# A change to a kernel

A Trainium2 kernel in raw Bass. Each change is traced through the code before it is run; then its result is given, and at the end why.

## The inputs

From the reference program:

~~~python
kernel_name = 'mk_gnn_preln_d4_gnn_r16_9c8155'
~~~

The reference program's inputs, by name, type and shape:

~~~text
x: float32 [3125, 64]
src: int32 [100000]
dst: int32 [100000]
edge_attr_64: float32 [100000, 64]
L0_gnn_W: float32 [8, 64, 64]
L0_gnn_a: float32 [8, 128, 1]
L0_gnn_merge_kernel: float32 [512, 64]
L1_gnn_w1_l: float32 [64, 64]
L1_gnn_b1: float32 [64]
L1_gnn_w1_r: float32 [64, 64]
L1_gnn_w2_l: float32 [64, 64]
L1_gnn_b2: float32 [64]
L1_gnn_w2_r: float32 [64, 64]
L2_gnn_W: float32 [64, 128]
L2_gnn_b: float32 [64]
L3_gnn_W_att: float32 [64, 512]
L3_gnn_att_src: float32 [8, 64]
L3_gnn_att_dst: float32 [8, 64]
L3_gnn_bias_att: float32 [64]
L3_gnn_W1: float32 [64, 128]
L3_gnn_b1: float32 [128]
L3_gnn_W2: float32 [128, 64]
L3_gnn_b2: float32 [64]
L3_gnn_ln1_g: float32 [64]
L3_gnn_ln1_b: float32 [64]
L3_gnn_ln2_g: float32 [64]
L3_gnn_ln2_b: float32 [64]
~~~

## The kernel

This version passes the check below. Parts that the changes do not touch are left out, as marked.

~~~python
from contextlib import ExitStack
import concourse.bass as bass
from concourse import mybir
from concourse.bass import OrderedEngineSet
F32 = mybir.dt.float32
BF16 = mybir.dt.bfloat16
F16 = mybir.dt.float16
I32 = mybir.dt.int32
ALU = mybir.AluOpType
ACT = mybir.ActivationFunctionType
AX = mybir.AxisListType
N, E, F, H = 3125, 100000, 64, 8
P = 125
W = N // P
T = 4
SLOTS = 4
U = 8
G = E // (P * T)
LANES = 128
GROUP = LANES * T
G0 = -(-E // GROUP)
# ... lines 22 to 31 left out
C = -(-E // LANES)
REST = E - (LANES - 1) * C
PADS = LANES * C - E
# ... lines 35 to 51 left out
J = 16
# ... lines 53 to 55 left out
STEPS = 4
PART = 64
# ... lines 58 to 63 left out
def load_group(nc, steps, k):
    _, values = nc.values_load_multi_w_load_instructions(
        steps.group[0:1, bass.ds(k, 1)], engines=[mybir.EngineType.SP], min_val=0, max_val=G0 - 1,
# ... lines 67 to 75 left out
def rounds(nc, eng, step, load=None, steps=K, u=U):
    last = steps // u - 1
# ... lines 78 to 86 left out
    with nc.Fori(1, last, 1, engines=OrderedEngineSet([eng.engine]), hint_back_edge=True) as q:
        one_round(q)
    one_round(last)
def load_windows(nc, engine, steps, first):
    _, values = nc.values_load_multi_w_load_instructions(
        steps.window[0:1, bass.ds(first + PAD, U)], engines=[engine], min_val=0, max_val=W - 1,
        skip_runtime_bounds_check_because="order_edges counts the windows, from 0 to W - 1")
    return values
def early(q, j, n=SLOTS):
    return isinstance(q, int) and q == 0 and j < n
def uses(q, j):
    return q * (U // SLOTS) + j // SLOTS
def after(q, j, n=1, count=Q):
# ... lines 100 to 102 left out
def before(q, j):
    if early(q, j, 1):
        return None
    return (q, j - 1) if j else (q - 1, U - 1)
def over(ap, shape):
    return ap.to_broadcast(list(shape))
# ... lines 109 to 121 left out
class Scope:
# ... lines 123 to 126 left out
    def sb(self, name, shape, dt=F32):
        return self.stack.enter_context(self.nc.sbuf_tensor(f"{self.tag}_{name}", shape, dt))
    def ps(self, name, shape=(128, 512)):
        return self.stack.enter_context(self.nc.psum_tensor(f"{self.tag}_{name}", list(shape), F32))
# ... lines 131 to 134 left out
    def pool_dma_sems(self, name, n):
        return [self.stack.enter_context(self.nc.semaphore(f"{self.tag}_{name}{i}")) for i in range(n)]
class StepSems:
    NAMES = ("rel_ready", "hot_ready", "turned", "turned_copied", "near_ready", "z_ready", "leaky_ready", "less_max",
             "score_ready", "att_ready", "msg_ready", "sums_ready", "acc_ready", "zeroed", "gather_go", "load_go")
# ... lines 140 to 145 left out
    def begin(self, gathers):
# ... lines 147 to 152 left out
        if gathers:
            self.base += 16 * T * K // SLOTS
        return base
def pack_windows(v, own, windows, moves, weights, words_f, words):
# ... lines 157 to 160 left out
        last = v.memset(weights[:, i:i + 1], float(2 ** (FIELD + i - 1) if i else 1))
    own(last)
    own(v.tensor_tensor(moves, moves, over(weights.unsqueeze(1), tuple(moves.shape)), ALU.mult))
# ... lines 164 to 167 left out
        self.nc, self.engine, self.kind, self.words, self.count, self.last = nc, engine, kind, words, count, -1
    def window(self, k):
        assert k == self.last + 1
        self.last = k
# ... lines 172 to 188 left out
        return self.engine.snap(place).with_bounds(min_val=0, max_val=ring - 1)
# ... lines 190 to 193 left out
def layer_norm(nc, own, s, x, y, relu=True):
# ... lines 195 to 197 left out
    own(v.tensor_tensor(s.cen[:, :, :], x, over(s.mean[:, :].unsqueeze(2), (P, W, F)), ALU.subtract))
# ... lines 199 to 208 left out
    own(v.tensor_tensor(y, s.cen[:, :, :], over(s.var[:, :].unsqueeze(2), (P, W, F)), ALU.mult))
# ... lines 210 to 221 left out
def set_up(nc, m, io):
    with ExitStack() as stack:
# ... lines 224 to 228 left out
        blank, pad_records = s.sem("blank"), s.sb("pad_records", [TILE, (G0 * GROUP - E - PADS) // TILE, 2], I32)
        block = stack.enter_context(nc.Block())
        @block.sync
        def _(sp):
            loads = [
                (m.x[:, :, :], io["x"].rearrange("(w p) f -> p w f", p=P)),
                (m.last_key[:, :], io["dst"].rearrange("(j p e) -> p j e", p=100, e=P * T)[:, :, P * T - 1]),
# ... lines 236 to 241 left out
            for run, edges in ((m.src_run, io["src"]), (m.dst_run, io["dst"])):
                for lo, hi in ((0, WIDE), (WIDE, LANES - 1)):
                    loads.append((run[lo:hi, :], edges[lo * C:hi * C].rearrange("(p c) -> p c", c=C)))
                loads.append((run[LANES - 1:LANES, 0:REST], edges[E - REST:E].rearrange("(p c) -> p c", p=1)))
            for out, in_ in loads:
                sp.dma_start(out, in_, allow_slow_non_contiguous=in_.shape[0] == 100).then_inc(loaded, 16)
            rows = m.records[E + PADS:G0 * GROUP, :].rearrange("(p c) a -> p c a", p=TILE)
# ... lines 249 to 251 left out
        def _(pool):
# ... lines 253 to 258 left out
            own(g.memset(m.ident[:, :], 0.0))
            own(g.affine_select(out=m.ident[:, :], in_=m.ident[:, :], compare_op=ALU.not_equal, fill=1.0,
# ... lines 261 to 268 left out
        def _(dve):
# ... lines 270 to 278 left out
            nc.vector.tensor_scalar(m.edge_iota[:, :], group_ints[:, :], float(GROUP), float(GROUP - 1), ALU.mult, ALU.add)
def plan_steps(nc, own, s, m, steps=K):
    v = nc.vector
    own(v.tensor_tensor(s.finish[:, :], s.last_window[:, :], m.group_iota[:, :], ALU.add))
    for j in range(2):
        own(v.tensor_scalar(s.done[:, j, 0:steps], m.step_iota[0:100, 0:steps], s.finish[:, j:j + 1], None, ALU.is_gt))
def order_edges(nc, m):
    with ExitStack() as stack:
# ... lines 287 to 294 left out
        key = s.sb("key", [LANES, C])
        win = s.sb("win", [LANES, C])
        mask = s.sb("mask", [LANES, C])
        one = s.sb("one", [LANES, C])
        count = s.sb("count", [LANES, W, C])
        place = s.sb("place", [LANES, C])
        totals = s.sb("totals", [LANES, W])
        base = s.sb("base", [128, W])
        cum = s.sb("cum", [128, W])
        code = s.sb("code", [LANES, C, 2])
# ... lines 305 to 308 left out
        ps = s.ps("sums")
        ps2 = s.ps("before")
        block = stack.enter_context(nc.Block())
        def finish_steps(dve, own, table, n):
# ... lines 313 to 316 left out
            own(v.tensor_scalar(table.first_node[:, :], table.window_f[:, :], float(P), None, ALU.mult))
# ... lines 318 to 339 left out
        def _(dve):
# ... lines 341 to 344 left out
            own(v.tensor_tensor(fine_flags[:, :, :], over(last_key[:, :].unsqueeze(2), (100, 2, V - 1)),
                                over(fine_bounds[0:100, :].unsqueeze(1), (100, 2, V - 1)), ALU.is_ge))
# ... lines 347 to 373 left out
            own(v.tensor_tensor_scan(cum[0:LANES, :], one[:, 0:W], ps[0:LANES, 0:W], 0.0, ALU.mult, ALU.add))
            own(v.tensor_tensor(base[0:LANES, :], cum[0:LANES, :], ps[0:LANES, 0:W], ALU.subtract))
            own(v.tensor_tensor(base[0:LANES, :], base[0:LANES, :], ps2[0:LANES, 0:W], ALU.add))
            v.tensor_tensor(base[0:LANES, :], base[0:LANES, :], totals[:, :], ALU.subtract).then_inc(base_ready, 1)
# ... lines 378 to 392 left out
            own(v.tensor_tensor(flags[:, :, :], over(m.edge_iota[:, :].unsqueeze(2), (100, 2, W - 1)),
                                over(cum[0:100, 0:W - 1].unsqueeze(1), (100, 2, W - 1)), ALU.is_ge))
# ... lines 395 to 399 left out
        def _(pe):
            def add_up(n, steps=K):
                pe.wait_ge(to_pe, n)
                nc.tensor.matmul(ps[:, 0:steps], m.ones[0:100, :], s.done[:, 0, 0:steps], start=True, stop=False)
                nc.tensor.matmul(ps[:, 0:steps], m.ones[0:100, :], s.done[:, 1, 0:steps], start=False,
# ... lines 405 to 407 left out
            nc.tensor.matmul(ps[0:LANES, 0:W], m.ones[:, :], totals[:, :], start=True, stop=True)
            nc.tensor.matmul(ps2[0:LANES, 0:W], m.upto[:, :], totals[:, :], start=True,
# ... lines 410 to 412 left out
        def _(act):
            act.wait_ge(base_ready, 1)
            for w in range(W):
                nc.scalar.activation(count[:, w, :], count[:, w, :], ACT.Identity, bias=base[0:LANES, w:w + 1]).then_inc(based, 1)
        @block.sync
        def _(sp):
            sp.wait_ge(coded, 1)
            sp.dma_start(m.codes[:, :].rearrange("(p c) a -> p c a", p=LANES), code[:, :, :]).then_inc(codes_written, 16)
            sp.wait_ge(codes_written, 16)
def scatter_and_tables(nc, m):
    with ExitStack() as stack:
        s = Scope(nc, stack, "l0tab", m.shared)
        slot_place = [s.sb(f"place{i}", [LANES, BATCH], I32) for i in range(2)]
        slot_record = [s.sb(f"record{i}", [LANES, BATCH, 2], I32) for i in range(2)]
# ... lines 427 to 431 left out
        def _(pool):
            def half(i, b, n=BATCH):
                if not (isinstance(i, int) and i == 0):
                    pool.wait_ge(sent[b], 16 * BATCH * i)
                nc.gpsimd.tensor_copy(slot_place[b][:, 0:n], m.place[:, bass.ds(BATCH * (2 * i + b), n)])
                nc.gpsimd.tensor_copy(slot_record[b][:, 0:n, :],
                                      m.record[:, bass.ds(BATCH * (2 * i + b), n), :]).then_inc(staged, 1)
                pool.wait_ge(staged, 2 * i + b + 1)
                pool.sem_inc(go, 1)
                for t in range(n):
                    pool.indirect_dma_start(
                        m.records[:, :], bass.IndirectOffsetOnAxis(ap=slot_place[b][:, t:t + 1], axis=0),
# ... lines 444 to 456 left out
class Count:
    def __init__(self, nc, s, m):
        self.nc, self.m = nc, m
        self.codes = [s.sb(f"codes{i}", [P, T, 2]) for i in range(DEEP)]
        self.pair_hot = [s.sb(f"pair_hot{i}", [P, T, CW], BF16) for i in range(2)]
        self.src_hot = [s.sb(f"src_hot{i}", [P, T, P], BF16) for i in range(2)]
        self.off = [s.sb(f"off{i}", [P, T, P]) for i in range(2)]
        self.off_ready, self.src_hot_ready = s.sem("off_ready"), s.sem("src_hot_ready")
        self.sum = [s.sb(f"sum{i}", [P, 2, CW // 2]) for i in range(DEEP)]
        self.ps = [s.ps(f"count_ps{i}", (128, 2, 512)) for i in range(2)]
# ... lines 467 to 472 left out
    def sp(self, sp):
        nc, m = self.nc, self.m
        def store(q, j, v):
            sp.wait_ge(self.sum_ready, UV * q + j + 1)
            sp.sem_inc(self.go, 1)
            sp.dma_start(m.counts[bass.ds(v, 1), :, :].rearrange("v i c -> i (v c)"),
                         self.sum[j % DEEP][:, :, :].rearrange("p a c -> p (a c)")).then_inc(self.sum_out[j % DEEP], 16)
        def step(q, j, values):
            k = UV * q + j
            g, place = values
            if not early(q, j, DEEP):
# ... lines 484 to 487 left out
            sp.dma_start(self.codes[j % DEEP][:, :, :],
                         m.codes[bass.ds(g * (P * T), P * T), :].rearrange("(p t) a -> p t a", t=T)
                         ).then_inc(self.codes_in[j % DEEP], 16)
            if not early(q, j, TRAIL):
# ... lines 492 to 496 left out
        rounds(nc, sp, step, load, steps=KV, u=UV)
# ... lines 498 to 502 left out
    def values(self, table, k, n, count=UV):
        _, values = self.nc.values_load_multi_w_load_instructions(
            table[0:1, bass.ds(k, count)], engines=[mybir.EngineType.SP], min_val=0, max_val=n - 1,
            skip_runtime_bounds_check_because="order_edges counts groups and windows within their bounds")
        return values
    def dve(self, dve):
        nc, m, v = self.nc, self.m, self.nc.vector
        def add(q, j):
            k, b = UV * q + j, j % 2
            dve.wait_ge(self.count_ready, k + 1)
            if early(q, j, 1):
# ... lines 514 to 516 left out
            if not early(q, j, DEEP):
                dve.wait_ge(self.sum_out[j % DEEP], 16 * self.uses(q, j))
            v.scalar_tensor_tensor(self.sum[j % DEEP][:, :, :], self.sum[(j - 1) % DEEP][:, :, :],
                                   m.fine.same[0:P, bass.ds(k, 1)], self.ps[b][0:P, :, 0:CW // 2],
                                   ALU.mult, ALU.add).then_inc(self.sum_ready, 1)
        def step(q, j):
            k, b = UV * q + j, j % 2
            dve.wait_ge(self.codes_in[j % DEEP], 16 * (self.uses(q, j) + 1))
            if not early(q, j, 2):
                dve.wait_ge(self.count_ready, k - 1)
            for t in range(T):
                last = v.tensor_scalar(self.pair_hot[b][:, t, :], m.code_iota[:, :], m.fine.first[0:P, bass.ds(k, 1)],
                                       self.codes[j % DEEP][:, t, 1:2], ALU.add, ALU.is_equal)
            last.then_inc(self.hot_ready, 1)
            if not early(q, j, 1):
                add(*((q, j - 1) if j else (q - 1, UV - 1)))
        rounds(nc, dve, step, steps=KV, u=UV)
        add(KV // UV - 1, UV - 1)
    def act(self, act):
        nc, m = self.nc, self.m
        def step(q, j):
            k, b = UV * q + j, j % 2
            act.wait_ge(self.codes_in[j % DEEP], 16 * (self.uses(q, j) + 1))
            for t in range(T):
# ... lines 541 to 543 left out
            if not early(q, j, 2):
# ... lines 545 to 548 left out
        rounds(nc, act, step, steps=KV, u=UV)
    def pe(self, pe):
        nc = self.nc
        def step(q, j):
# ... lines 553 to 555 left out
            if not early(q, j, 2):
                pe.wait_ge(self.sum_ready, k - 1)
            for t in range(T):
                for c in range(2):
                    last = nc.tensor.matmul(self.ps[b][0:P, c, 0:CW // 2], self.src_hot[b][:, t, :],
                                            self.pair_hot[b][:, t, c * (CW // 2):(c + 1) * (CW // 2)],
                                            start=(t == 0), stop=(t == T - 1))
            last.then_inc(self.count_ready, 1)
        rounds(nc, pe, step, steps=KV, u=UV)
class Tables:
# ... lines 566 to 579 left out
    def write(self, block, x, wt, at, table_score, count=None):
        nc, m, s = self.nc, self.m, self.s
        near = 1 - table_score
        @block.vector
        def _(dve):
# ... lines 585 to 592 left out
            own(v.tensor_copy(m.near[:, :, :], both[:, :, near, :]))
            own(v.tensor_copy(m.far[:, :, :], both[:, :, table_score, :]))
            v.tensor_copy(self.graph_rows[:, :, F:R], m.far[:, :, :]).then_inc(self.rows_ready, 1)
            split3(nc, own, s, m.near[:, :, :], [m.near_parts[:, :, i, 0:H] for i in range(3)])
# ... lines 597 to 599 left out
        def _(pe):
# ... lines 601 to 607 left out
            for c in range((W + 3) // 4):
                if c >= 2:
                    pe.wait_ge(self.copied, c - 1)
                for w in range(4 * c, min(4 * c + 4, W)):
                    o = (w % 4) * P
                    last = nc.tensor.transpose(self.ps_t[c % 2][0:F, o:o + P], m.h[:, w, :], m.ident[0:P, 0:P])
# ... lines 614 to 623 left out
        def _(act):
            norm_root(nc, act, s, 1)
            for c in range((W + 3) // 4):
                act.wait_ge(self.turned, c + 1)
                n = P * (min(4 * c + 4, W) - 4 * c)
                nc.scalar.activation(self.h_turned[:, 4 * c * P:4 * c * P + n], self.ps_t[c % 2][0:F, 0:n],
                                     ACT.Copy).then_inc(self.copied, 1)
            if count:
                count.act(act)
        @block.sync
        def _(sp):
            sp.wait_ge(self.rows_ready, 1)
            sp.dma_start(m.table[:, :].rearrange("(w p) c -> p w c", p=P),
                         self.graph_rows[:, :, :]).then_inc(self.written, 16)
            sp.wait_ge(self.written, 16)
            if count:
                count.sp(sp)
def attend(nc, m, tag, steps):
    with ExitStack() as stack:
# ... lines 643 to 649 stand in the diff
        score = [s.sb(f"score{i}", [LANES, T, H]) for i in range(2)]
        msg = [s.sb(f"msg{i}", [LANES, T, HF + H]) for i in range(2)]
        att = [x[:, :, HF:HF + H] for x in msg]
# ... lines 653 to 658 stand in the diff
         att_ready, msg_ready, sums_ready, acc_ready, zeroed, gather_go, load_go) = (m.sems.by_name[n] for n in m.sems.NAMES)
        block = stack.enter_context(nc.Block())
        @block.sync
        def _(sp):
            def load(q, j):
                k = U * q + j
                g = load_group(nc, steps, k)
                if not early(q, j):
                    sp.wait_ge(hot_ready, k - 3)
                    sp.sem_inc(load_go, 1)
                    sp.wait_ge(rows_in[j % SLOTS], 16 * T * uses(q, j))
                    sp.sem_inc(load_go, 1)
                sp.dma_start(pairs[j % SLOTS][:, :],
                             m.records[bass.ds(g * GROUP, GROUP), :].rearrange("(p t) c -> p (t c)", t=T)
                             ).then_inc(keys_in[j % SLOTS], 16)
            rounds(nc, sp, load)
        @block.gpsimd
        def _(pool):
            nc.gpsimd.memset(m.acc[:, :, :], 0.0).then_inc(zeroed, 1)
            def gather(q, j):
                k = U * q + j
                pool.wait_ge(keys_in[j % SLOTS], 16 * (uses(q, j) + 1))
                if not early(q, j):
                    pool.wait_ge(msg_ready, k - 3)
                pool.sem_inc(gather_go, 1)
                for t in range(T):
                    pool.indirect_dma_start(
                        rows[j % SLOTS][:, t, :], None, m.table[:, :],
                        bass.IndirectOffsetOnAxis(ap=pairs[j % SLOTS][:, 2 * t + 1:2 * t + 2], axis=0)).then_inc(rows_in[j % SLOTS], 16)
            rounds(nc, pool, gather)
        @block.vector
        def _(dve):
            v = nc.vector
            def one_hot(q, j):
                k = U * q + j
# ... lines 694 to 703 stand in the diff
                dve.wait_ge(near_ready, k + 1)
                dve.wait_ge(rows_in[j % SLOTS], 16 * T * (uses(q, j) + 1))
                near = near_ps[b][:, 0:T * H].rearrange("p (t c) -> p t c", t=T)
                v.tensor_tensor(z[b][:, :, :], near[:, :, 0:H], rows[j % SLOTS][:, :, F:R], ALU.add).then_inc(z_ready, 1)
                dve.wait_ge(z_ready, k + 1)
                v.scalar_tensor_tensor(z[b][:, :, :], z[b][:, :, :], 0.2, z[b][:, :, :], ALU.mult,
                                       ALU.max).then_inc(leaky_ready, 1)
                dve.wait_ge(leaky_ready, k + 1)
                if not early(q, j, 2):
                    dve.wait_ge(att_ready, k - 1)
                v.tensor_scalar(score[b][:, :, :], z[b][:, :, :], -2.0, 2.0, ALU.max, ALU.min).then_inc(score_ready, 1)
            def messages(q, j):
                k, b = U * q + j, j % 2
                dve.wait_ge(att_ready, k + 1)
# ... lines 718 to 724 stand in the diff
                if not early(q, j, 1):
                    dve.wait_ge(acc_ready, k)
                here = m.acc[:, bass.ds(w, 1), :].rearrange("p a (c f) -> p (a c) f", c=2)
                v.tensor_tensor(here, here, sum_ps[b][0:P, :, 0:HALF], ALU.add).then_inc(acc_ready, 1)
            def step(q, j, window_before):
                if after(q, j, 2):
                    one_hot(*after(q, j, 2))
                messages(q, j)
                if after(q, j, 1):
                    scores(*after(q, j, 1))
                if before(q, j):
                    accumulate(*before(q, j), window_before)
            dve.wait_ge(zeroed, 1)
            one_hot(0, 0)
            one_hot(0, 1)
            scores(0, 0)
            rounds(nc, dve, step, lambda q: load_windows(nc, mybir.EngineType.DVE, steps, U * q - 1))
            accumulate(Q - 1, U - 1, load_windows(nc, mybir.EngineType.DVE, steps, K - 1)[0])
        @block.tensor
        def _(pe):
            def turn(q, j):
                k, b = U * q + j, j % 2
                pe.wait_ge(hot_ready, k + 1)
                if not early(q, j, 2):
                    pe.wait_ge(turned_copied, k - 1)
                for t in range(T):
                    last = nc.tensor.transpose(turn_ps[b][0:P, t * LANES:(t + 1) * LANES], hot[j % SLOTS][:, t, :], m.ident[:, :])
                last.then_inc(turned, 1)
            def near(q, j, w):
                k, b = U * q + j, j % 2
                pe.wait_ge(turned_copied, k + 1)
                if not early(q, j, 2):
                    pe.wait_ge(score_ready, k - 1)
                for t in range(T):
                    for i in range(3):
                        last = nc.tensor.matmul(near_ps[b][:, t * H:(t + 1) * H],
                                                hot_turned[b][:, t * LANES:(t + 1) * LANES],
                                                m.near_parts[:, bass.ds(w, 1), i, 0:H].rearrange("p a c -> p (a c)"),
                                                start=(i == 0), stop=(i == 2))
                last.then_inc(near_ready, 1)
            def sums(q, j):
                k, b = U * q + j, j % 2
                pe.wait_ge(msg_ready, k + 1)
                if not early(q, j, 2):
                    pe.wait_ge(acc_ready, k - 1)
                for c in range(2):
                    for t in range(T):
                        last = nc.tensor.matmul(sum_ps[b][0:P, c, 0:HALF], hot[j % SLOTS][:, t, :],
                                                msg[b][:, t, c * HALF:(c + 1) * HALF], start=(t == 0), stop=(t == T - 1))
                last.then_inc(sums_ready, 1)
            def step(q, j, window_behind):
                if after(q, j, 1):
                    near(*after(q, j, 1), window_behind)
                if after(q, j, 2):
                    turn(*after(q, j, 2))
                sums(q, j)
            turn(0, 0)
            near(0, 0, load_windows(nc, mybir.EngineType.PE, steps, 0)[0])
            turn(0, 1)
            rounds(nc, pe, step, lambda q: load_windows(nc, mybir.EngineType.PE, steps, U * q + 1))
        @block.scalar
        def _(act):
            def copy(q, j):
                k, b = U * q + j, j % 2
                act.wait_ge(turned, k + 1)
                if not early(q, j, 2):
                    act.wait_ge(near_ready, k - 1)
                nc.scalar.activation(hot_turned[b][:, :], turn_ps[b][0:P, 0:GROUP], ACT.Copy).then_inc(turned_copied, 1)
            def exponential(q, j):
                k, b = U * q + j, j % 2
# ... lines 795 to 800 stand in the diff
                    copy(*after(q, j, 1))
                exponential(q, j)
            copy(0, 0)
            rounds(nc, act, step)
def count_sum(nc, m, tag, with_tiles=False):
    chunks = [(w, min(AT_ONCE, W - w)) for w in range(0, W, AT_ONCE)]
    with ExitStack() as stack:
        s = Scope(nc, stack, tag, m.shared)
        h_one = s.sb("h_one", [P, W, F + 1])
        counts = [s.sb(f"counts{i}", [P, AT_ONCE * V // W, CW]) for i in range(2)]
        sums = [s.sb(f"sums{i}", [F + 1, AT_ONCE * P]) for i in range(2)]
        ps = [s.ps(f"ps{i}") for i in range(2)]
        turned_ps = [s.ps(f"turned_ps{i}") for i in range(2)]
        counts_in = s.sems("counts_in", 2)
        h_ready, sums_ready, sums_copied, turned, done = (
            s.sem(n) for n in ("h_ready", "sums_ready", "sums_copied", "turned", "done"))
        tiles = Tiles(nc, s, m) if with_tiles else None
# ... lines 818 to 847 left out
        def _(act):
            for c, (w, n) in enumerate(chunks):
# ... lines 850 to 852 left out
                nc.scalar.activation(sums[c % 2][:, 0:n * P], ps[c % 2][0:F + 1, 0:n * P], ACT.Copy).then_inc(sums_copied, 1)
        @block.tensor
        def _(pe):
            def turn(c):
# ... lines 857 to 860 left out
                for i in range(n):
                    last = nc.tensor.transpose(turned_ps[c % 2][0:P, i * (F + 1):(i + 1) * (F + 1)],
                                               sums[c % 2][:, i * P:(i + 1) * P], m.ident[0:F + 1, 0:F + 1])
# ... lines 864 to 881 left out
class Tiles:
# ... lines 883 to 886 left out
        self.bounds, self.last = s.sb("bounds", [TILE, W - 1]), s.sb("last_of_tile", [TILE, TB])
# ... lines 888 to 894 left out
        self.ps = s.ps("tiles_ps", (128, 2, 512))
# ... lines 896 to 915 left out
    def find_finish(self, dve):
# ... lines 917 to 925 left out
        own(v.tensor_tensor(self.flags[:, :, :], over(self.last[:, :].unsqueeze(2), (TILE, TB, W - 1)),
                            over(self.bounds[:, :].unsqueeze(1), (TILE, TB, W - 1)), ALU.is_ge))
# ... lines 928 to 934 left out
    def count_finished(self, pe):
        pe.wait_ge(self.to_pe, 1)
        for b in range(TB):
            nc, o = self.nc, b % 4 * TILE
            nc.tensor.transpose(self.src_ps[:, b // 4, o:o + TILE], self.src_f[:, b, :], self.m.ident[:, :])
# ... lines 940 to 969 left out
    def relate(self, dve):
# ... lines 971 to 973 left out
        rel, window = halves
        self.own(v.scalar_tensor_tensor(rel, window, -float(P), self.ps[:, :, 0:KT // 2], ALU.mult, ALU.add))
def tile_sum(nc, m, tag, edge_attr):
    rounds_n, batches = -(-STEPS2 // U), (TILES + U - 1) // U
    with ExitStack() as stack:
# ... lines 979 to 981 left out
        hot = [s.sb(f"hot{i}", [TILE, U, P]) for i in range(4)]
        sum_ps = [s.ps(f"sum_ps{i}") for i in range(4)]
        hot_ready, msg_ready, sums_ready, acc_ready, zeroed = (
            s.sem(n) for n in ("hot_ready", "msg_ready", "sums_ready", "acc_ready", "zeroed"))
# ... lines 986 to 996 left out
        def _(sp):
            for b in range(batches):
# ... lines 999 to 1002 left out
                if b >= RING:
                    sp.wait_ge(msg_ready, b - RING + 1)
# ... lines 1005 to 1012 left out
        def _(pool):
            nc.gpsimd.memset(m.acc[:, :, 0:F], 0.0).then_inc(zeroed, 1)
            windows3.gpsimd(pool)
            for b in range(batches):
                if b >= RING:
                    pool.wait_ge(sums_ready, finished(b))
                for t in range(tiles_of(b)):
                    k = U * b + t
                    pool.indirect_dma_start(rows[:, b % RING, t, :], None, m.hidden_rows[:, :],
                                            bass.IndirectOffsetOnAxis(ap=m.tile_src[:, k:k + 1], axis=0)
                                            ).then_inc(rows_in[b % RING], 16)
        @block.vector
        def _(dve):
            v, unpack = nc.vector, Unpack(nc, nc.vector, mybir.EngineType.DVE, m.tile_words, W)
            def one_hot(r):
                if r >= 4:
                    dve.wait_ge(sums_ready, r - 3)
                v.tensor_tensor(hot[r % 4][:, :, :], over(m.tile_rel[:, U * r:U * r + U].unsqueeze(2), (TILE, U, P)),
                                over(m.node_row[:, :].unsqueeze(1), (TILE, U, P)), ALU.is_equal).then_inc(hot_ready, 1)
            def messages(b):
                dve.wait_ge(rows_in[b % RING], m.rows_base[b % RING] + 16 * U * (b // RING) + 16 * tiles_of(b))
                dve.wait_ge(attr_in[b % RING], 16 * (b // RING + 1) + (16 if b + 1 == batches else 0))
                v.tensor_tensor(rows[:, b % RING, :, :], rows[:, b % RING, :, :], attr[:, b % RING, :, :],
                                ALU.mult).then_inc(msg_ready, 1)
            def accumulate(r):
                dve.wait_ge(sums_ready, r + 1)
                for k in steps_of(r):
# ... lines 1040 to 1042 left out
                    here, j = m.acc[:, bass.ds(window, 1), 0:F], k - U * r
                    v.tensor_tensor(here, here, sum_ps[r % 4][0:P, j * F:(j + 1) * F].unsqueeze(1),
# ... lines 1045 to 1061 left out
        def _(pe):
            unpack = Unpack(nc, nc.tensor, mybir.EngineType.PE, m.tile_words, W)
            for r in range(rounds_n):
# ... lines 1065 to 1069 left out
                if r < batches:
                    pe.wait_ge(msg_ready, r + 1)
# ... lines 1072 to 1074 left out
                for k in steps_of(r):
                    j, place = k - U * r, unpack.place(k, unpack.window(k), U * RING)
                    last = nc.tensor.matmul(sum_ps[r % 4][0:P, j * F:(j + 1) * F], hot[r % 4][:, j, :],
                                            flat[:, bass.ds(place, 1), :].rearrange("p a f -> p (a f)"),
# ... lines 1079 to 1084 left out
class Heads:
# ... lines 1086 to 1092 left out
    def pe(self, pe, value):
        nc, m = self.nc, self.m
        def turn(w):
# ... lines 1096 to 1099 left out
            for c in range(4):
                last = nc.tensor.transpose(self.ps_t[w % 2][:, c * P:(c + 1) * P], m.acc[:, w, c * 128:(c + 1) * 128],
                                           m.ident[0:P, 0:P])
# ... lines 1103 to 1113 left out
    def act(self, act):
        for w in range(W):
# ... lines 1116 to 1118 left out
            self.nc.scalar.activation(self.turned_sb[w % 2][:, :], self.ps_t[w % 2][:, 0:4 * P],
                                      ACT.Copy).then_inc(self.copied, 1)
# ... lines 1121 to 1124 left out
class Dense:
# ... lines 1126 to 1131 left out
    def pe_turn(self, pe, cat, width):
        pe.wait_ge(self.ready, 1)
        for c in range(self.chunks):
            if c >= 2:
                pe.wait_ge(self.copied, c - 1)
            for w in range(4 * c, min(4 * c + 4, W)):
                o = (w % 4) * P
                last = self.nc.tensor.transpose(self.ps_t[c % 2][0:width, o:o + P], cat[:, w, 0:width], self.m.ident[0:P, 0:P])
# ... lines 1140 to 1146 left out
    def act(self, act, width):
        for c in range(self.chunks):
            act.wait_ge(self.turned, c + 1)
            n = P * (min(4 * c + 4, W) - 4 * c)
            self.nc.scalar.activation(self.turned_sb[0:width, 4 * c * P:4 * c * P + n], self.ps_t[c % 2][0:width, 0:n],
                                      ACT.Copy).then_inc(self.copied, 1)
# ... lines 1153 to 1156 left out
def finish_layer0(nc, m):
    with ExitStack() as stack:
# ... lines 1159 to 1170 left out
        def _(dve):
# ... lines 1172 to 1174 left out
            for w in range(0, W, BLOCK):
                v.tensor_tensor(by_head(m.acc, w), by_head(m.acc, w), over(inv[:, w:w + BLOCK, :].unsqueeze(3), (P, BLOCK, H, F)),
# ... lines 1177 to 1196 left out
        def _(act):
            act.wait_ge(value_ready, 1)
            nc.scalar.activation(value[:, :, :], value_ps[:, 0:4 * F].rearrange("p (c f) -> p c f", f=F),
                                 ACT.Copy).then_inc(value_copied, 1)
# ... lines 1201 to 1207 left out
def finish_mean(nc, m, tag, weight, bias, kind):
    with ExitStack() as stack:
# ... lines 1210 to 1219 left out
        def _(dve):
# ... lines 1221 to 1225 left out
            own(v.tensor_tensor(cat[:, :, 0:F], m.acc[:, :, 0:F], over(inv[:, :].unsqueeze(2), (P, W, F)), ALU.mult))
            v.tensor_copy(cat[:, :, F:2 * F], m.h[:, :, :]).then_inc(dense.ready, 1)
            dve.wait_ge(dense.out_ready, 1)
            for w0, n, out in dense.banks():
                b = over(bias.unsqueeze(1), (P, n, F))
# ... lines 1231 to 1263 left out
class Windows3:
# ... lines 1265 to 1271 left out
        self.bounds, self.last = s.sb("w3_bounds", [TILE, NW - 1]), s.sb("w3_last", [TILE, TB])
# ... lines 1273 to 1284 left out
        self.ps, self.small = s.ps("w3_ps", (128, 2, 512)), s.ps("w3_small")
# ... lines 1286 to 1313 left out
    def fill(self, sp):
        m = self.m
        sp.wait_ge(self.blanks, 1)
        sp.dma_start(m.firsts[0:E_PAD, :].rearrange("(p a c) h -> p a (c h)", p=TILE, c=46),
                     over(self.blank[:, :, :].rearrange("p c h -> p (c h)").unsqueeze(1), (TILE, TILES // 46, 46 * 2 * H))
# ... lines 1319 to 1327 left out
    def find_finish(self, dve):
# ... lines 1329 to 1344 left out
        own(v.tensor_tensor(self.flags[:, :, :], over(self.last[:, :].unsqueeze(2), (TILE, TB, NW - 1)),
                            over(self.bounds[:, :].unsqueeze(1), (TILE, TB, NW - 1)), ALU.is_ge))
        own(v.tensor_reduce(self.finish[:, :], self.flags[:, :, :], AX.X, ALU.add))
        own(v.tensor_tensor(self.finish[:, :], self.finish[:, :], self.index[:, :], ALU.add))
        for i in range(2):
            own(v.tensor_scalar(self.starts[:, 0, :, i], self.key[:, :, 0], m.ident[:, PART * i:PART * i + 1], None, ALU.mult))
            own(v.tensor_scalar(self.starts[:, 1, :, i], self.finish[:, :], m.ident[:, PART * i + PART - 1:PART * i + PART],
# ... lines 1352 to 1389 left out
        before, inside = self.small[0:P, 64:64 + W], self.small[0:P, 128:128 + W]
# ... lines 1391 to 1417 left out
    def relate(self, dve):
        v = self.nc.vector
        dve.wait_ge(self.from_pe, 2)
        rel, window = (x.rearrange("p (c k) -> p c k", c=2) for x in (self.m.rel3[:, :], self.window_f[:, :]))
        self.own(v.scalar_tensor_tensor(rel, window, -float(J), self.ps[:, :, 0:KJ // 2], ALU.mult, ALU.add))
def tables3(nc, m):
    with ExitStack() as stack:
# ... lines 1425 to 1438 left out
        def _(dve):
# ... lines 1440 to 1448 left out
            near, own_loop = m.values3[:, :, 0:H], m.values3[:, :, H:2 * H]
            v.tensor_copy(rows[:, :, F + 1:R3], both[:, :, 0, :]).then_inc(rows_ready, 1)
            own(v.tensor_copy(near, both[:, :, 1, :]))
            own(v.tensor_tensor(own_loop, near, both[:, :, 0, :], ALU.add))
# ... lines 1453 to 1455 left out
        def _(pe):
# ... lines 1457 to 1463 left out
            for c in range(chunks):
                if c >= 2:
                    pe.wait_ge(copied, c - 1)
                for w in range(4 * c, min(4 * c + 4, W)):
                    o = (w % 4) * P
                    last = nc.tensor.transpose(ps_t[c % 2][0:F, o:o + P], m.h[:, w, :], m.ident[0:P, 0:P])
# ... lines 1470 to 1477 left out
        def _(act):
            norm_root(nc, act, s, 1)
            for c in range(chunks):
                act.wait_ge(turned, c + 1)
                n = P * (min(4 * c + 4, W) - 4 * c)
                nc.scalar.activation(h_turned[:, 4 * c * P:4 * c * P + n], ps_t[c % 2][0:F, 0:n], ACT.Copy).then_inc(copied, 1)
# ... lines 1484 to 1494 left out
def attend3(nc, m):
    groups = -(-STEPS3 // STEPS)
    with ExitStack() as stack:
        s = Scope(nc, stack, "l3", m.shared)
        rows = s.sb("rows", [TILE, RING3, R3])
        att = s.sb("att", [TILE, RING3, H])
        hot = [s.sb(f"hot{i}", [TILE, STEPS, H, J]) for i in range(3)]
# ... lines 1502 to 1507 left out
        near = spare[0:PART, :].rearrange("p (h e) -> p h e", h=H)
# ... lines 1509 to 1520 left out
        att_ps, small_ps = s.ps("att_ps"), s.ps("small_ps")
# ... lines 1522 to 1577 left out
        def _(pool):
            nc.gpsimd.memset(key_i[2][:, :], -1).then_inc(keys_blank, 1)
            for w in range(W):
                pool.indirect_dma_start(m.firsts[:, :], bass.IndirectOffsetOnAxis(ap=m.first_edge[:, w:w + 1], axis=0),
                                        m.values3[:, w, :], None).then_inc(scattered, 16)
            for p in range(NP):
                n = part_tiles(p)
                pool.indirect_dma_start(tile_first[0:n, p, :], None, m.node_values[:, :],
                                        bass.IndirectOffsetOnAxis(ap=m.first_tile[0:n, p:p + 1], axis=0)).then_inc(firsts_in, 16)
            for t in range(TILES):
                if t >= RING3 and t % 8 == 0:
                    pool.wait_ge(sums_ready, (t + 7 - RING3 + NW - 1) // STEPS + 1)
                pool.indirect_dma_start(rows[:, t % RING3, :], None, m.table3[:, :],
                                        bass.IndirectOffsetOnAxis(ap=m.tile_src[:, t:t + 1], axis=0)
                                        ).then_inc(rows_in[t // PART % 4], 16)
            pool.wait_ge(top_written, 16 * NP)
            for c in range(2 * J):
                pool.indirect_dma_start(found[:, c // J, c % J, :], None, m.reference[:, :],
                                        bass.IndirectOffsetOnAxis(ap=m.found_index[:, c // J, c % J:c % J + 1], axis=0)
                                        ).then_inc(found_in, 16)
        @block.vector
        def _(dve):
            own, v = Own(dve, own_sem), nc.vector
            unpack, windows = Unpack(nc, nc.vector, mybir.EngineType.DVE, m.words3, NW), {}
            def prepare(p):
# ... lines 1603 to 1615 left out
                for h in range(H):
                    last = v.tensor_tensor_scan(near[N_, h, :], same[N_, 0:TILE], raw[N_, :, h], 0.0, ALU.mult, ALU.add)
# ... lines 1618 to 1620 left out
                own(v.tensor_tensor(z[N_, :, :], far, near[N_, :, :], ALU.add))
# ... lines 1622 to 1625 left out
                for h in range(H):
                    last = v.tensor_tensor_scan(near[N_, h, :], gate[N_, 0:TILE], top[N_, h, :], -FAR, ALU.add, ALU.max)
                own(last)
                for h in range(H):
                    last = v.tensor_tensor_scan(top[N_, h, ::-1], gate[N_, 1:TILE + 1][:, ::-1], near[N_, h, ::-1], -FAR,
# ... lines 1631 to 1634 left out
                v.tensor_copy(pack[N_, 2, :], over(key[N_, 0:1], (n, H)))
                v.tensor_copy(pack[N_, 3, :], over(key[N_, TILE - 1:TILE], (n, H))).then_inc(packed, 1)
# ... lines 1637 to 1656 left out
                if p:
# ... lines 1658 to 1660 left out
                    own(v.scalar_tensor_tensor(factor[:, bass.ds(values[0], 1)], small_ps[:, 4 * PART + 2 * H:4 * PART + 2 * H + 1],
# ... lines 1662 to 1672 left out
            def build(g):
                if g >= 3:
                    dve.wait_ge(sums_ready, g - 2)
                for k in steps_of(g):
                    windows[k] = unpack.window(k)
                    last = v.scalar_tensor_tensor(
                        hot[g % 3][:, k - STEPS * g, :, :], over(m.window_iota[:, :].unsqueeze(1), (TILE, H, J)), m.rel3[:, k:k + 1],
                        over(att[:, bass.ds(unpack.place(k, windows[k], RING3), 1), :].rearrange("p a h -> p (a h)").unsqueeze(2), (TILE, H, J)),
# ... lines 1681 to 1697 left out
            v.tensor_copy(select[:, :, :], over(m.ident[0:H, 0:H].unsqueeze(2), (H, H, J))).then_inc(select_ready, 1)
# ... lines 1699 to 1770 left out
        def _(act):
            for p in range(NP):
                n = part_tiles(p)
                act.wait_ge(change_ready, p + 1)
                nc.scalar.activation(shrink[:, :], change[:, :], ACT.Exp).then_inc(shrink_ready, 1)
                act.wait_ge(z_ready, p + 1)
                nc.scalar.activation(z[0:n, :, :], z[0:n, :, :], ACT.Exp).then_inc(exp_ready, 1)
                nc.scalar.activation(top_out[0:n].rearrange("p e h -> p h e"), top[0:n, :, :], ACT.Copy).then_inc(top_copied, 1)
                act.wait_ge(att_turned, p + 1)
                place = PART * p % RING3
                nc.scalar.activation(att[:, place:place + n, :].rearrange("p t h -> p h t"),
                                     att_ps[:, :].rearrange("p (h t) -> p h t", h=H)[:, :, 0:n], ACT.Copy).then_inc(att_ready, 1)
# ... lines 1783 to 1788 left out
def finish_layer3(nc, m, io, out):
    with ExitStack() as stack:
# ... lines 1791 to 1818 left out
        def _(dve):
# ... lines 1820 to 1824 left out
            v.tensor_copy(spread[:, :, :], over(m.ident[0:J, 0:J].unsqueeze(1), (J, H, J))).then_inc(spread_ready, 1)
            for w in range(W):
# ... lines 1827 to 1829 left out
                v.tensor_tensor(mine, ps_r[w % 2][:, :].rearrange("p (i f) -> p i f", f=F),
                                over(m.loop3[:, o:o + per].unsqueeze(2), shape), ALU.mult).then_inc(share_used, 1)
                dve.wait_ge(share_used, w + 1)
                own(v.tensor_tensor(here, here, mine, ALU.add))
                v.tensor_tensor(here, here, over(inv[:, o:o + per].unsqueeze(2), shape), ALU.mult).then_inc(acc_ready, 1)
# ... lines 1835 to 1899 left out
        def _(act):
            for w in range(W):
                if w >= 2:
                    act.wait_ge(heads_out, w - 1)
                for a in range(2):
                    act.wait_ge(turned, 2 * w + a + 1)
                    nc.scalar.activation(turned_sb[w % 2][:, :, a * BLK // 2:(a + 1) * BLK // 2].rearrange("f h (i j) -> f i h j", j=J),
                                         ps_t[a][0:F, :].rearrange("f (i h j) -> f i h j", h=H, j=J),
                                         ACT.Copy).then_inc(copied, 1)
# ... lines 1909 to 1934 left out
def program(nc, io, out):
    m = Memory()
    with ExitStack() as stack:
        def sb(name, shape, dt=F32):
            return stack.enter_context(nc.sbuf_tensor(name, shape, dt))
        def ints(name, shape):
            return sb(name, shape, I32)
        m.ident, m.ones, m.upto = (sb(n, [128, 128]) for n in ("ident", "ones", "upto"))
# ... lines 1943 to 1962 left out
        with ExitStack() as first:
            def first_sb(name, shape, dt=F32):
                return first.enter_context(nc.sbuf_tensor(name, shape, dt))
# ... lines 1966 to 1971 left out
            with ExitStack() as layer0:
                def layer0_sb(name, shape, dt=F32):
                    return layer0.enter_context(nc.sbuf_tensor(name, shape, dt))
# ... lines 1975 to 1983 left out
                m.near, m.far = layer0_sb("near", [P, W, H]), layer0_sb("far", [P, W, H])
                m.near_parts = layer0_sb("near_parts", [P, W, 3, 2 * H], BF16)
                with ExitStack() as early:
                    def early_sb(name, shape, dt=F32):
                        return early.enter_context(nc.sbuf_tensor(name, shape, dt))
# ... lines 1989 to 2046 left out
~~~

## The check

Each version is built for the chip and then run in the instruction-level simulator with its race detector on. The run must end, and the outputs must be finite and agree with the reference within bounds. A version can fail by a data race, a semaphore race, a deadlock, NaN or inf, wrong values, a read of memory that it has not written, or a refusal by the build. The simulator fills memory that was never written with NaN and refuses most reads of bytes that still belong to an earlier tile.

## Change 1, to the kernel above

~~~diff
--- before.py
+++ after.py
@@ -643,7 +643,6 @@
         s = Scope(nc, stack, tag, m.shared)
         pairs = [s.sb(f"pairs{i}", [LANES, 2 * T], I32) for i in range(4)]
         rows = [s.sb(f"rows{i}", [LANES, T, R]) for i in range(4)]
-        rel = [s.sb(f"rel{i}", [LANES, T]) for i in range(4)]
         hot = [s.sb(f"hot{i}", [LANES, T, P]) for i in range(4)]
         hot_turned = [s.sb(f"hot_turned{i}", [P, GROUP], BF16) for i in range(2)]
         z = [s.sb(f"z{i}", [LANES, T, H]) for i in range(2)]
@@ -653,6 +652,8 @@
         turn_ps = [s.ps(f"turn_ps{i}") for i in range(2)]
         near_ps = [s.ps(f"near_ps{i}") for i in range(2)]
         sum_ps = [s.ps(f"sum_ps{i}", (128, 2, 512)) for i in range(2)]
+        att_ps = [x[:, 128:128 + T * H].rearrange("p (t h) -> p t h", h=H) for x in near_ps]
+        rel = [near_ps[i % 2][:, 256 + 64 * (i // 2):256 + 64 * (i // 2) + T] for i in range(4)]
         m.sems.begin(gathers=True)
         keys_in, rows_in = m.sems.keys_in, m.sems.gathered
         (rel_ready, hot_ready, turned, turned_copied, near_ready, z_ready, leaky_ready, less_max, score_ready,
@@ -694,10 +695,10 @@
                 dve.wait_ge(keys_in[j % SLOTS], 16 * (uses(q, j) + 1))
                 if not early(q, j):
                     dve.wait_ge(sums_ready, k - 3)
-                v.tensor_scalar(rel[j % SLOTS][:, :], pairs[j % SLOTS][:, 0:2 * T:2], steps.first_node[:, bass.ds(k, 1)], None,
+                v.tensor_scalar(rel[j % SLOTS], pairs[j % SLOTS][:, 0:2 * T:2], steps.first_node[:, bass.ds(k, 1)], None,
                                 ALU.subtract).then_inc(rel_ready, 1)
                 dve.wait_ge(rel_ready, k + 1)
-                v.tensor_tensor(hot[j % SLOTS][:, :, :], over(rel[j % SLOTS][:, :].unsqueeze(2), (LANES, T, P)),
+                v.tensor_tensor(hot[j % SLOTS][:, :, :], over(rel[j % SLOTS].unsqueeze(2), (LANES, T, P)),
                                 over(m.node_row[:, :].unsqueeze(1), (LANES, T, P)), ALU.is_equal).then_inc(hot_ready, 1)
             def scores(q, j):
                 k, b = U * q + j, j % 2
@@ -718,7 +719,7 @@
                 if not early(q, j, 2):
                     dve.wait_ge(sums_ready, k - 1)
                 v.tensor_tensor(msg[b][:, :, 0:HF].rearrange("p t (h f) -> p t h f", h=H), over(rows[j % SLOTS][:, :, 0:F].unsqueeze(2), (LANES, T, H, F)),
-                                over(att[b].unsqueeze(3), (LANES, T, H, F)), ALU.mult).then_inc(msg_ready, 1)
+                                over(att_ps[b].unsqueeze(3), (LANES, T, H, F)), ALU.mult).then_inc(msg_ready, 1)
             def accumulate(q, j, w):
                 k, b = U * q + j, j % 2
                 dve.wait_ge(sums_ready, k + 1)
@@ -795,6 +796,7 @@
                 act.wait_ge(score_ready, k + 1)
                 if not early(q, j, 2):
                     act.wait_ge(sums_ready, k - 1)
+                nc.scalar.activation(att_ps[b], score[b][:, :, :], ACT.Exp)
                 nc.scalar.activation(att[b], score[b][:, :, :], ACT.Exp).then_inc(att_ready, 1)
             def step(q, j):
                 if after(q, j, 1):
~~~

### Trace

1. Hunks in order.
   - Hunk 1 drops the four SBUF `rel` tiles.
   - Hunk 2 makes `att_ps[b]` columns 128 to 159 of `near_ps[b]`, and makes `rel[i]` four columns at 256 or 320 of `near_ps[i % 2]`.
   - Hunk 3 points the `one_hot` write and read at the new `rel`.
   - Hunk 4 makes `messages` read `att_ps[b]` instead of `att[b]`.
   - Hunk 5 adds an ACT `Exp` into `att_ps[b]`, without an increment, before the one into `att[b]`.

2. Space and columns. `near_ps[i]` has the default shape (128, 512) fp32, one 2 KiB bank. The near matmuls use columns 0 to 31, `att_ps` 128 to 159, and `rel` 256 to 259 and 320 to 323. No bytes overlap. PSUM holds 2 + 2 + 4 = 8 banks, as before. All three users now share the bank of parity b.

3. Operand legality. The `rel` write is fp32 from VectorE. The `is_equal` reads `rel` from PSUM and `node_row`, which it can take as its one PSUM input only if `node_row` is not in PSUM; its allocation is left out, but it was already used beside SBUF tiles. `messages` reads `att_ps` from PSUM and `rows` from SBUF, again one PSUM input. ScalarE writes fp32 to PSUM. The shapes are [128, 4], [128, 4, 8] and a broadcast over f. Nothing here is refused.

4. Are the new bytes written before they are read? `rel[j % SLOTS]` is written, then `dve.wait_ge(rel_ready, k + 1)` precedes the read. `att_ps[b]` is written by the first `Exp`, and the second carries `att_ready`. ScalarE's queue is strict FIFO per the Trainium skill's PSUM page, and `messages` waits `att_ready, k + 1`. The printed code uses the same one-increment-on-the-last form in the `pair_hot` loop on DVE. No unwritten read is seen.

5. Does PE collide with the new readers? near(k+2) writes bank k % 2.
   - It sits in PE step k+1, after sums(k) of step k, which waits `msg_ready, k + 1`. So messages(k) has finished reading `att_ps[k % 2]`, and exponential(k) came before that.
   - For `rel`: near(k+2) waits `turned_copied, k + 3`, which follows turn(k+2), which waits `hot_ready, k + 3`. So one_hot(k+2) is complete.
   - In the other direction, one_hot(k+2) follows scores(k) on DVE, which waited `near_ready, k + 1`.
   The first matmul's `start` clears written-bits over the bank, not data, so `att_ps` and `rel` values survive. PE is ordered against both.

6. Is ACT ordered against DVE in one bank? exponential(k) writes `att_ps[k % 2]` after `act.wait_ge(score_ready, k + 1)`. DVE raises that in scores(k), at the end of step k-1 before accumulate(k-2)... the index needs care: `before(q, j)` in step k-1 gives k-2. Then DVE step k begins with one_hot(k+2), whose `rel` bank is (k+2) % 2 = k % 2, the same bank.

7. First trip with numbers. DVE runs one_hot(0), one_hot(1), scores(0), and `score_ready` becomes 1. Step 0 has no accumulate before it, so one_hot(2) comes next: it waits `keys_in[2]` for 16, is `early`, then writes `near_ps[0][:, 320:324]`, waits `rel_ready` 3, and reads it over 500 elements per partition. On ACT, copy(0), then step 0: copy(1) waits `turned` 2, then exponential(0) waits `score_ready` 1 and writes `near_ps[0][:, 128:160]`. Does anything hold one against the other? `messages(0)` waits `att_ready` 1, but only after one_hot(2). ACT waits neither `rel_ready` nor `hot_ready` 3. Nothing orders them.

8. Middle trip, k = 10. one_hot(12) waits `keys_in[0]` and `sums_ready` 9, that is sums(8). exponential(10) waits `score_ready` 11 and `sums_ready` 9. Both are released at nearly the same time, both in bank 0, on partitions 0 to 127. At the last trips `after(q, j, 2)` yields nothing (its body is left out), so the pair disappears at the end only.

9. Does the disjointness of columns excuse it? The PSUM page of the Trainium skill says that two engines on the same bank and quadrant at once raise `PSUM_COLLISION`, ScalarE against VectorE included, at disjoint columns too, and that colliding writes are mostly dropped and reads corrupted. So it does not.

10. Remaining place: scores(k+1) reads `near_ps[(k+1) % 2]`. ACT's exponential(k-1) in that bank ended before messages(k-1), which precedes it on DVE. exponential(k+1) follows `score_ready`. Closed.

11. Weighing. No deadlock is added, since no wait or increment count changed, and the values would be right if nothing collided. The one fault is the unordered ACT write of `att_ps[k % 2]` against the DVE write and read of `rel[(k + 2) % 4]` in one bank, from the first step on. The forecast is a PSUM bank conflict reported as a race; the doubt is only whether the detector judges by bank or by bytes.

Verdict before the run: it fails with a data race (chance of passing: 21 in 100).

### Result

The version failed with a data race.

~~~text
PsumBankConflict: PSUM bank conflict (core 0): DVE WRITE(l0_near_ps0) and the earlier Activation WRITE(l0_near_ps0) both use PSUM bank 2, partitions 0-31, and nothing orders them: the earlier instruction is Activation instruction #1656 and engine DVE is only synchronized with Activation instructions through #1654.
Prior Instruction I-5935 : ACT Activation wait:S[step_score_ready]>=1 out=[dt.float32@l0_near_ps0_set+128:[[512, 128], [1, 32]]] in=[dt.float32@l0_score0_set:[[32, 128], [1, 32]], 0, 1, 0] func=ActivationFunctionType.Exp 
Current Instruction I-3936 : DVE TensorScalarPtr wait:S[step_keys_in2]>=16 out=[dt.float32@l0_near_ps0_set+320:[[512, 128], [1, 4]]] in=[dt.int32@l0_pairs2_set:[[8, 128], [2, 4]], dt.float32@by_src_first_set+2:[[224, 128], [1, 1]]] op0=AluOpType.subtract reverse0=False op1=AluOpType.bypass reverse1=False apply_transpose=False is_tensor_scalar_addr=False is_scalar_tensor_tensor=False is_tensor_tensor_scan=False negate_second_output=False  update:S[step_rel_ready]++1
~~~

## Trying a fix

Step 7 found this. Activation #1656 is exponential(0) writing `att_ps[0]` at +128; the DVE instruction is one_hot(2) writing `rel[2]` at +320, holding only `step_keys_in2` >= 16. DVE is synchronized through #1654. In general, one_hot(k) needs `att_ready` at k - 1.

~~~diff
--- before.py
+++ after.py
@@ -696,4 +696,6 @@
                 if not early(q, j):
                     dve.wait_ge(sums_ready, k - 3)
+                if not early(q, j, 2):
+                    dve.wait_ge(att_ready, k - 1)
                 v.tensor_scalar(rel[j % SLOTS], pairs[j % SLOTS][:, 0:2 * T:2], steps.first_node[:, bass.ds(k, 1)], None,
                                 ALU.subtract).then_inc(rel_ready, 1)
~~~

one_hot(k) now follows exponential(k-2), while exponential(k) already waits for scores(k), later on DVE than one_hot(k). No cycle appears: exponential(k-2) needs scores(k-2) and hot tiles up to k-1, all earlier on DVE, and messages(k-2) waits for the same count next. The increment to k comes after scores(k-1), hence after this wait. PE order holds by step 5. What remains is a fault in unseen lines or in PSUM access rules. Chance of passing: 88 in 100.

The patched version passed the check.

The run confirms that waiting for `att_ready` at `k - 1` in `one_hot` removes the conflict, and no second fault showed; the patched version was not run on a chip. It cures the fault, as the ACT and DVE accesses to the shared bank are now ordered both ways; step 5 gives the order of PE. Both `att_ps` and `rel` stay in PSUM. It gives up the overlap of exponential(k) with one_hot(k + 2), and the equal wait in `scores` is redundant.

## Why change 1 failed

In the passing kernel `rel` and `att` lay in SBUF, so ACT never touched `near_ps`, and the missing order between exponential(k) and one_hot(k + 2) was harmless.

The deciding rule, same bank and quadrant even at disjoint columns, is in the PSUM page of the Trainium skill and in the message. By that page a chip would be harmed whenever the two accesses overlap in time: `PSUM_COLLISION`, mostly dropped writes and wrong reads.

The trace in hindsight. The forecast was right. Step 7 decided it, and step 8 holds for the middle trips. Step 11's doubt, whether the detector judges "by bank or by bytes", is settled: the message objects by bank at disjoint columns. The patched version also bears out step 11 in calling this the one fault. Step 3 leaned on the left-out allocation of `node_row`, and step 8 on the left-out body of `after`.

To carry over. When buffers that different engines read or write are packed into one PSUM bank, check that waits order every cross-engine pair of accesses to the same bank and quadrant, directly or through another engine. This includes reads against reads and pairs from different loop trips, and disjoint columns do not separate them.
